# A change to a kernel

A Trainium2 kernel in raw Bass. Each change is traced through the code before it is run; then its result is given, and at the end why.

## The inputs

From the reference program:

~~~python
kernel_name = 'mk_vit_tower_d1_tok_img768_r4_8af5f6'
~~~

The reference program's inputs, by name, type and shape:

~~~text
x: float32 [32, 3, 96, 96]
L0_tok_proj_w: float32 [192, 768]
L0_tok_proj_b: float32 [192]
L0_attn_ww1: float32 [2304, 192]
L0_attn_ww2: float32 [192, 768]
L0_attn_bb2: float32 [192]
L0_attn_sx1: float32 []
L0_attn_zx1: float32 []
L0_attn_sw1: float32 []
L0_attn_zw1: float32 []
L0_attn_sq: float32 []
L0_attn_zq: float32 []
L0_attn_sk: float32 []
L0_attn_zk: float32 []
L0_attn_sa: float32 []
L0_attn_za: float32 []
L0_attn_sv: float32 []
L0_attn_zv: float32 []
L0_attn_sx2: float32 []
L0_attn_zx2: float32 []
L0_attn_sw2: float32 []
L0_attn_zw2: float32 []
L0_ffn_Wg: float32 [192, 4]
L0_ffn_bg: float32 [4]
L0_ffn_W1: float32 [4, 192, 768]
L0_ffn_b1: float32 [4, 768]
L0_ffn_W2: float32 [4, 768, 192]
L0_ffn_b2: float32 [4, 192]
~~~

## The kernel

This version passes the check below. Parts that the changes do not touch are left out, as marked.

~~~python
from contextlib import ExitStack
import concourse.bass as bass
from concourse import mybir
F32 = mybir.dt.float32
BF16 = mybir.dt.bfloat16
F16 = mybir.dt.float16
I16 = mybir.dt.int16
I32 = mybir.dt.int32
U32 = mybir.dt.uint32
ALU = mybir.AluOpType
ACT = mybir.ActivationFunctionType
AX = mybir.AxisListType
P = 128
ROUND = 1.5 * 2.0 ** 23
QMAX = 15.0
EPS = 1e-5
WSCALE = 64.0
YB = 4
NCONST = 3 + 4 + 3 + 4 + 12
X1, W1Q, QQ, KQ, AQ, VQ, X2, W2Q = range(8)
def vit_kernel(nc, patches_d, proj_w_d, proj_b_d, quant_d, ww1_d, ww2_d, bb2_d,
               gate_w_d, gate_b_d, w1_d, b1_d, w2_d, b2_d, out_d):
    _, TT, KE, _ = patches_d.shape
    T = TT * P
    E = proj_w_d.shape[2]
    EC = E // 2
    NTOK = 36
    IMGS = T // NTOK
    PAIRS = IMGS // 2
    HEADS, DH = 12, 64
    INNER = HEADS * DH
    HB = INNER // P
    _, NEXP, HM = b1_d.shape
    HID = HM * P
    CH = 288
    CI = CH // NTOK
    CHUNKS = T // CH
    PPC = PAIRS // CHUNKS
    HT = HEADS * NTOK
    TRI = 3
    TR = TRI * NTOK
    TRIS = HEADS // TRI
    G3 = HEADS // (2 * TRI)
    SG = 2 * TRIS
    SLOT_TILES = (T + NEXP * (P - 1)) // P
    SLOTS = SLOT_TILES * P
    ROW = 2 * E + 4
    QG, VG = HB // 2, PPC
    with ExitStack() as ctx:
        def sb(name, shape, dt=F32):
            return ctx.enter_context(nc.sbuf_tensor(name, shape, dt))
        def sem(name):
            return ctx.enter_context(nc.semaphore(name))
        def psum(name, shape):
            return ctx.enter_context(nc.psum_tensor(name, shape, F32))
        lin_bank = [psum(f"lin_bank{i}", [P, 2, 512]) for i in range(2)]
        score_bank = psum("score_bank", [P, 512])
        probT_bank = psum("probT_bank", [P, 512])
        head_bank = psum("head_bank", [P, 2, 512])
        proj_bank = score_bank[:, SG * NTOK:SG * NTOK + E]
        xnT_bank = head_bank[:, 0, 256:512]
        gate_bank = head_bank[:, 1, 256:256 + TT * 4]
        emb_bank = [head_bank[:, 0], head_bank[:, 1], lin_bank[1][:, 0], lin_bank[1][:, 1]]
        up_bank = [lin_bank[i // 2][:, i % 2] for i in range(4)]
        slotT_bank = [score_bank[:], probT_bank[:]]
        down_bank = [head_bank[:, 0], head_bank[:, 1]]
        patches = sb("patches", [P, TT, KE, P])
        proj_w = sb("proj_w", [P, KE, E])
        proj_b = sb("proj_b", [P, E])
        bb2 = sb("bb2", [P, E])
        quant = sb("quant", [P, 16])
        early = sb("early", [P, 6 * INNER])
        ww1 = early[0:EC].rearrange("p (c n) -> p c n", c=2)
        ww1q = sb("ww1q", [EC, 2, 3 * INNER], BF16)
        ww2 = sb("ww2", [P, HB, E])
        ww2q = sb("ww2q", [P, HB, E], BF16)
# ... lines 77 to 82 left out
        ident = sb("ident", [P, P])
        identb = sb("identb", [P, P], BF16)
        identh = sb("identh", [P, P], F16)
        before = sb("before", [P, P], BF16)
        ones = sb("ones", [P, P], BF16)
        row = sb("row", [P, TT, ROW])
        row16 = row[:].rearrange("p t n -> p (t n)").bitcast(F16).rearrange("p (t n) -> p t n", t=TT)
        blank = sb("blank", [P, ROW])
        stats = sb("stats", [P, 2, 6])
        mv = sb("mv", [P, TT, 2])
        veps = sb("veps", [P, TT])
        rstd = sb("rstd", [P, TT])
        rscale = sb("rscale", [P, TT])
        nhalf = sb("nhalf", [P, 1])
        xint = sb("xint", [P, 2, E], I16)
        xq = sb("xq", [P, TT, E], BF16)
        xqT = sb("xqT", [EC, 2, IMGS, DH], BF16)
        qkint = sb("qkint", [P, 2 * HB, CH], I16)
        QROW = G3 * CI * 4 * TR
        q = sb("q", [P, 2 * QROW + P - TR], BF16)
        q_slots = q[:, 0:2 * QROW].rearrange("p (b g i s n) -> p b g i s n", b=2, g=G3, i=CI, n=NTOK)
        k = sb("k", [P, 2, HB, CH], BF16)
        vint = sb("vint", [P, 2, INNER], I16)
        wint = vint
        VB = 2 * PPC - 1
# ... lines 108 to 159 left out
        slots_d = nc.dram_tensor("slots", (SLOTS, ROW), F32).ap()
# ... lines 161 to 168 left out
        pool_step, ident_ok, pad_ok, qpad_ok, blank_ok, const_ok, setup, scales_ok, psum_clear = map(sem, (
            "pool_step", "ident_ok", "pad_ok", "qpad_ok", "blank_ok", "const_ok", "setup", "scales_ok", "psum_clear"))
        w_int, w_quant, emb_ps, h_ok, stat_ok, aggr_ok, var_ok, rstd_ok, rscale_ok, norm_ok, xq_ok = map(sem, (
            "w_int", "w_quant", "emb_ps", "h_ok", "stat_ok", "aggr_ok", "var_ok", "rstd_ok", "rscale_ok",
            "norm_ok", "xq_ok"))
        hb_ok, xqT_ps, xqT_ok = map(sem, ("hb_ok", "xqT_ps", "xqT_ok"))
# ... lines 175 to 184 left out
        STEPS = PAIRS + 8
        def lin_groups(i):
            if i == -1:
                return [("q", 0, n) for n in range(QG)] + [("k", 0, n) for n in range(QG)]
            out = []
            c, r = divmod(i, PPC)
            if i < 2:
                out += [("v", 0, n) for n in range(i * VG // 2, (i + 1) * VG // 2)]
            if c + 1 < CHUNKS:
                if r == 0:
                    out += [("q", c + 1, n) for n in range(QG)]
                if r == 1:
                    out += [("k", c + 1, n) for n in range(QG)]
                if r >= 2:
                    out += [("v", c + 1, n) for n in range((r - 2) * VG // 2, (r - 1) * VG // 2)]
            return out
        def tiles_at(i, delay):
            return [t for t in range(TT) if i - delay == 4 + min(2 * t, t + TT - 2)]
# ... lines 203 to 207 left out
        SPLITS = [(1, e, c) for e in range(NEXP) for c in range(2)] + [(2, e, c) for e in range(NEXP) for c in range(2)]
        def split_views(n):
            which, e, c = SPLITS[n]
            if which == 1:
                return w1f[:, e, c], w1[:, e, 0, c], w1[:, e, 1, c]
            ms = slice(c * HM // 2, (c + 1) * HM // 2)
            return w2f[:, e, ms], w2[:, e, ms, 0], w2[:, e, ms, 1]
        WCH = [(s, c) for s in range(3) for c in range(2)] + [(3, c) for c in range(2)]
        def weight_views(n):
            s, c = WCH[n]
            if s < 3:
                cols = slice(s * INNER, (s + 1) * INNER)
                return W1Q, ww1[:, c, cols], wint[0:EC, n % 2], ww1q[:, c, cols]
            ms = slice(c * HB // 2, (c + 1) * HB // 2)
            return W2Q, ww2[:, ms], wint[:, n % 2, 0:HB // 2 * E].rearrange("p (m n) -> p m n", n=E), ww2q[:, ms]
        def groups(x):
            return x.rearrange("p (h n) -> p h n", n=NTOK)
        block = ctx.enter_context(nc.Block())
        @block.sync
        def _(sp):
            sp.dma_start(quant[:], quant_d.partition_broadcast(P)).then_inc(quant_in, 16)
            sp.dma_start(proj_w[:], proj_w_d).then_inc(proj_in, 16)
            for t in range(TT):
                sp.dma_start(patches[:, t], patches_d[:, t]).then_inc(patch_in[t], 16)
                if t == 0:
                    sp.dma_start(proj_b[:], proj_b_d.partition_broadcast(P)).then_inc(bias_in, 16)
                    sp.dma_start(bb2[:], bb2_d.partition_broadcast(P)).then_inc(bb2_in, 16)
                if t == 2:
                    sp.dma_start(ww1, ww1_d).then_inc(ww1_in, 16)
            sp.dma_start(ww2[:], ww2_d).then_inc(ww2_in, 16)
            sp.dma_start(gate_w[:], gate_w_d).then_inc(gate_in, 16)
            sp.dma_start(gate_b[:], gate_b_d.partition_broadcast(P)).then_inc(gate_in, 16)
# ... lines 240 to 246 left out
            for e in range(NEXP):
                sp.wait_ge(wlo_ok, 2 * e + 2)
                sp.dma_start(w2f[:, e], w2_d[:, e]).then_inc(w2_in[e], 16)
            sp.wait_ge(wlo_ok, len(SPLITS))
            sp.wait_ge(scattered, 16 * TT)
            for j in range(SLOT_TILES):
                sp.dma_start(xs[:, j], slots_d[j * P:(j + 1) * P, :]).then_inc(xs_in[j], 16)
        @block.gpsimd
        def _(pool):
            gp = nc.gpsimd
            steps = [0]
            def step(ins):
                steps[0] += 1
                ins.then_inc(pool_step, 1)
                pool.wait_ge(pool_step, steps[0])
            step(gp.memset(ident[:], 0.0))
            step(gp.affine_select(out=ident[:], in_=ident[:], compare_op=ALU.not_equal, fill=1.0, base=0,
                                  pattern=[[-1, P]], channel_multiplier=1))
            gp.tensor_copy(identb[:], ident[:]).then_inc(ident_ok, 1)
            gp.tensor_copy(identh[:], ident[:]).then_inc(ident_ok, 1)
            gp.memset(nhalf[:], -0.5).then_inc(ident_ok, 1)
            gp.memset(xqT[:], 0.0).then_inc(pad_ok, 1)
            pool.wait_ge(ident_ok, 3)
            for t in range(3):
                pool.wait_ge(var_ok, t + 1)
                gp.tensor_tensor(rstd[:, t:t + 1], veps[:, t:t + 1], nhalf[:], ALU.pow).then_inc(rstd_ok, 1)
            gp.memset(q[:].bitcast(U32), 0).then_inc(qpad_ok, 1)
            for t in range(3, TT):
                pool.wait_ge(var_ok, t + 1)
                gp.tensor_tensor(rstd[:, t:t + 1], veps[:, t:t + 1], nhalf[:], ALU.pow).then_inc(rstd_ok, 1)
            pool.wait_ge(bb2_in, 16)
            for t in range(TT):
                pool.wait_ge(norm_ok, t + 1)
                gp.tensor_tensor(row[:, t, 0:E], row[:, t, 0:E], bb2[:], ALU.add).then_inc(hb_ok, 1)
            step(gp.memset(blank[:, 0:2 * E], 0.0))
            gp.iota(blank[:, 2 * E:ROW].bitcast(I32), pattern=[[0, 4]], base=T, channel_multiplier=1).then_inc(blank_ok, 1)
            gp.iota(row[:, :, 2 * E:ROW].bitcast(I32), pattern=[[P, TT], [0, 4]], base=0,
                    channel_multiplier=1).then_inc(blank_ok, 1)
            step(gp.memset(before[:], 1.0))
            gp.affine_select(out=before[:], in_=before[:], compare_op=ALU.is_gt, fill=0.0, base=0,
                             pattern=[[1, P]], channel_multiplier=-1).then_inc(const_ok, 1)
            gp.memset(ones[:], 1.0).then_inc(const_ok, 1)
            gp.memset(onehot[:, TT], 0.0).then_inc(const_ok, 1)
            for e in range(NEXP):
                gp.memset(prio[:, e:e + 1], float(NEXP - e)).then_inc(const_ok, 1)
                if e:
                    gp.memset(earlier[:, e, 0:e], 1.0).then_inc(const_ok, 1)
                gp.memset(earlier[:, e, e:], 0.0).then_inc(const_ok, 1)
            for j in range(SLOT_TILES):
                gp.memset(tile_no[:, j:j + 1], float(j)).then_inc(const_ok, 1)
            for t in range(TT):
                pool.wait_ge(var_ok, TT + t + 1)
                gp.tensor_tensor(rstd[:, t:t + 1], veps[:, t:t + 1], nhalf[:], ALU.pow).then_inc(rstd_ok, 1)
            pool.wait_ge(blank_out, 16 * SLOT_TILES)
            pool.wait_ge(xlo_ok, TT)
            pool.wait_ge(xhi_ok, TT)
            pool.wait_ge(slot_ok, 1)
            for t in range(TT):
                gp.indirect_dma_start(out=slots_d, out_offset=bass.IndirectOffsetOnAxis(ap=slot[:, t:t + 1], axis=0),
                                      in_=row[:, t, :], in_offset=None,
                                      bounds_check=SLOTS - 1, oob_is_err=False).then_inc(scattered, 16)
            for j in range(SLOT_TILES):
                pool.wait_ge(y_ok, j + 1)
                gp.indirect_dma_start(out=out_d, out_offset=bass.IndirectOffsetOnAxis(
                                          ap=xs[:, j, 2 * E:2 * E + 1].bitcast(I32), axis=0),
                                      in_=yo[:, j % YB, :], in_offset=None,
                                      bounds_check=T - 1, oob_is_err=False).then_inc(stored[j % YB], 16)
            for b in range(YB):
                pool.wait_ge(stored[b], 16 * (SLOT_TILES // YB))
        @block.scalar
        def _(act):
            a = nc.scalar
            def weights(n):
                s, w, wi, _ = weight_views(n)
                if n >= 2:
                    act.wait_ge(w_quant, n - 1)
                a.activation(wi, w, ACT.Copy, scale=inv[0:w.shape[0], s:s + 1]).then_inc(w_int, 1)
            def tokens_T(c):
                act.wait_ge(xqT_ps, c + 1)
                off = c * CH % P
                src = score_bank[0:EC, :].bitcast(BF16)[:, 0:2 * 3 * P].rearrange("p (c n) -> p c n", c=2)
                a.copy(xqT[:, :, c * CI:(c + 1) * CI, 0:NTOK],
                       src[:, :, off:off + CH].rearrange("p c (i n) -> p c i n", n=NTOK)).then_inc(xqT_ok, 1)
            def linear(x):
                kind, c, n = x
                j = lin_no[x]
                bank = lin_bank[j % 2]
                act.wait_ge(lin_ps, j + 1)
                if kind == "v":
                    p = c * PPC + n
                    if p == 0:
                        act.wait_ge(w_quant, len(WCH))
                    if p >= 2:
                        act.wait_ge(v_ok, p - 1)
                    a.activation(vint[:, p % 2].rearrange("p (s n) -> p s n", s=2), bank[:, :, 0:INNER // 2],
                                 ACT.Copy, scale=rv).then_inc(lin_int, 1)
                    return
                m = 2 * n
                if kind == "k":
                    m += HB
                if c >= 1 and n == 0:
                    act.wait_ge(q_ok if kind == "q" else k_ok, 4 * c if kind == "q" else c)
                a.activation(qkint[:, m:m + 2], bank[:, :, 0:CH], ACT.Copy,
                             scale=rq if kind == "q" else rk).then_inc(lin_int, 1)
            act.wait_ge(scales_ok, 1)
            act.wait_ge(ww1_in, 16)
            act.wait_ge(pad_ok, 1)
            for n in range(len(WCH)):
                if n == 6:
                    act.wait_ge(ww2_in, 16)
                weights(n)
                if n in (5, 7):
                    tokens_T((n - 5) // 2)
            for x in lin_groups(-1):
                linear(x)
            for c in range(2, CHUNKS):
                tokens_T(c)
            for i in range(STEPS):
                if 1 <= i <= len(SPLITS):
                    if i == 1:
                        act.wait_ge(w1_in, 16)
                    which, e, _ = SPLITS[i - 1]
                    if which == 2:
                        act.wait_ge(w2_in[e], 16)
                    w, whi, _ = split_views(i - 1)
                    a.activation(whi, w, ACT.Copy, scale=WSCALE).then_inc(whi_ok, 1)
                if i < PAIRS:
                    b = i % 2
                    act.wait_ge(dif_ok, i + 1)
                    if i >= 2:
                        act.wait_ge(aint_ok, i - 1)
                    a.activation(ex[0:TR, b], dif[0:TR, b], ACT.Exp, scale=cexp[0:TR]).then_inc(ex_ok, 1)
                for x in lin_groups(i)[:1]:
                    linear(x)
                p = i - 2
                if 0 <= p < PAIRS:
                    act.wait_ge(o_ps, p + 1)
                    if p >= 4 and p % 2 == 0:
                        act.wait_ge(o_ok, p // 2 - 1)
                    dst = oint[:, p // 2 % 2, :, (p % 2) * 2 * NTOK:(p % 2 + 1) * 2 * NTOK]
                    a.activation(dst.rearrange("p m (r n) -> p r m n", r=2),
                                 head_bank[:, :, 0:HB * NTOK].rearrange("p r (m n) -> p r m n", m=HB),
                                 ACT.Copy, scale=ro).then_inc(o_int, 1)
                for x in lin_groups(i)[1:]:
                    linear(x)
                for t in tiles_at(i, 2):
                    act.wait_ge(xn_ok, t + 1)
                    a.copy(row16[:, t, 2 * E:3 * E], xn[:, t % 2]).then_inc(xhi_ok, 1)
                p = i - 1
                if 0 <= p < PAIRS:
                    act.wait_ge(aT_ps, p + 1)
                    if p >= 2:
                        act.wait_ge(o_ps, p - 1)
                    a.copy(aT[:, p % 2], probT_bank[:, 0:HT // 2].bitcast(BF16)).then_inc(aT_ok, 1)
                for t in tiles_at(i, 3):
                    act.wait_ge(xnT_ps, t + 1)
                    if t >= 2:
                        act.wait_ge(gate_ps, t - 1)
                    a.copy(xnT[:, t % 2], xnT_bank[0:EC].rearrange(
                        "p (c n) -> p c n", c=2)).then_inc(xnT_ok, 1)
            act.wait_ge(const_ok, 1)
            a.activation(warm[:], nhalf[0:1], ACT.Gelu)
            act.wait_ge(b12_in, 32)
            act.wait_ge(expert_ok, 1)
            experts = [act.value_load(expert[0:1, j:j + 1], min_val=0, max_val=NEXP - 1) for j in range(SLOT_TILES)]
            for j, e in enumerate(experts):
                for m in range(HM):
                    n = j * HM + m
                    act.wait_ge(up_ps, n + 1)
                    if j >= 2 and m == 0:
                        act.wait_ge(glo_ok, j - 1)
                    a.activation(g[:, j % 2, m], up_bank[n % 4][:, 0:P], ACT.Gelu, scale=1.0 / WSCALE,
                                 bias=b1[:, bass.ds(e, 1), m]).then_inc(g_ok, 1)
        @block.vector
        def _(dve):
            d = nc.vector
            steps = [0]
            def step(ins):
                steps[0] += 1
                ins.then_inc(setup, 1)
                dve.wait_ge(setup, steps[0])
            def mul(out, x, y):
                step(d.tensor_tensor(out, x, y, ALU.mult))
            d.memset(score_bank[:], 0.0).then_inc(psum_clear, 1)
            d.memset(probT_bank[:], 0.0).then_inc(psum_clear, 1)
            dve.wait_ge(quant_in, 16)
            scl, zero = quant[:, 0:8], quant[:, 8:16]
            step(d.reciprocal(inv[:], scl))
            step(d.tensor_scalar(zr[:], zero, ROUND, ROUND, ALU.add, ALU.subtract))
            step(d.tensor_scalar(lo[:], zr[:], -1.0, None, ALU.mult))
            step(d.tensor_scalar(hi[:], zr[:], -1.0, QMAX, ALU.mult, ALU.add))
            mul(sxw, scl[:, X1:X1 + 1], scl[:, W1Q:W1Q + 1])
            mul(rq, sxw, inv[:, QQ:QQ + 1])
            mul(rk, sxw, inv[:, KQ:KQ + 1])
            mul(rv, sxw, inv[:, VQ:VQ + 1])
            mul(tmp, scl[:, QQ:QQ + 1], scl[:, KQ:KQ + 1])
# ... lines 443 to 447 left out
            def clip(out, x, s, n=P, base=0):
                return d.tensor_scalar(out, x, lo[base:base + n, s:s + 1], hi[base:base + n, s:s + 1],
                                       ALU.max, ALU.min)
            def weights(n):
                s, w, wi, wq = weight_views(n)
                dve.wait_ge(w_int, n + 1)
                clip(wq, wi, s, w.shape[0]).then_inc(w_quant, 1)
            def moments(t, n):
                d.bn_stats(stats[:, n % 2], row[:, t, 0:E]).then_inc(stat_ok, 1)
            def variance(t, n):
                dve.wait_ge(stat_ok, n + 1)
                d.bn_aggr(mv[:, t], stats[:, n % 2]).then_inc(aggr_ok, 1)
            def guard(t, n):
                dve.wait_ge(aggr_ok, n + 1)
                d.tensor_scalar(veps[:, t:t + 1], mv[:, t, 1:2], EPS, None, ALU.add).then_inc(var_ok, 1)
            def quant_tokens(t):
                dve.wait_ge(rstd_ok, t + 1)
                d.tensor_tensor(rscale[:, t:t + 1], rstd[:, t:t + 1], inv[:, X1:X1 + 1], ALU.mult).then_inc(rscale_ok, 1)
                dve.wait_ge(rscale_ok, t + 1)
                d.tensor_scalar(xint[:, t % 2], row[:, t, 0:E], mv[:, t, 0:1], rscale[:, t:t + 1],
                                ALU.subtract, ALU.mult).then_inc(norm_ok, 1)
                dve.wait_ge(norm_ok, t + 1)
                clip(xq[:, t], xint[:, t % 2], X1).then_inc(xq_ok, 1)
            def linear(x):
                kind, c, n = x
                dve.wait_ge(lin_int, lin_no[x] + 1)
                if kind == "q":
                    if c >= 2:
                        dve.wait_ge(s_ps, (c - 1) * PPC)
                    if c == 0:
                        dve.wait_ge(qpad_ok, 1)
                    for g in range(G3):
                        for upper in range(2):
                            rows = slice(DH * upper, DH * upper + DH)
                            clip(q_slots[rows, c % 2, g, :, upper:upper + 11:5], qkint[rows, TRI * g:TRI * (g + 1)].rearrange(
                                     "p t (i n) -> p i t n", n=NTOK), QQ, DH, DH * upper).then_inc(q_ok, 1)
                elif kind == "k":
                    if c >= 2:
                        dve.wait_ge(s_ps, (c - 1) * PPC)
                    clip(k[:, c % 2], qkint[:, HB:2 * HB], KQ).then_inc(k_ok, 1)
                else:
                    p = c * PPC + n
                    if p >= VB:
                        dve.wait_ge(o_ps, p - VB + 1)
                    clip(v[:, p % VB], vint[:, p % 2], VQ).then_inc(v_ok, 1)
            def clips_of(i):
                return [x for x in lin_groups(i) if x[0] == "v" or x[2] == QG - 1]
            for t in range(TT):
                dve.wait_ge(emb_ps, t + 1)
                if t == 0:
                    dve.wait_ge(bias_in, 16)
                d.tensor_tensor(row[:, t, 0:E], emb_bank[t % 4][:, 0:E], proj_b[:], ALU.add).then_inc(h_ok, 1)
                dve.wait_ge(h_ok, t + 1)
                moments(t, t)
                variance(t, t)
                guard(t, t)
                if t >= 1:
                    quant_tokens(t - 1)
                if t >= 2 and t - 2 < len(WCH):
                    weights(t - 2)
            quant_tokens(TT - 1)
            for n in range(TT - 2, len(WCH)):
                weights(n)
            for x in clips_of(-1):
                linear(x)
            for i in range(STEPS):
                new, old = i < PAIRS, 0 <= i - 1 < PAIRS
                b, p = i % 2, i - 1
                ob = p % 2
                for t in tiles_at(i, 1):
                    dve.wait_ge(pr_ps, t + 1)
                if new:
                    dve.wait_ge(s_ps, i + 1)
                    d.tensor_reduce(mx[0:TR, b], groups(score_bank[0:TR, 0:SG * NTOK]), AX.X, ALU.max).then_inc(mx_ok, 1)
                if old:
                    dve.wait_ge(ex_ok, p + 1)
                    d.tensor_reduce(den[0:TR, ob], groups(ex[0:TR, ob]), AX.X, ALU.add).then_inc(den_ok, 1)
                if new:
                    dve.wait_ge(mx_ok, i + 1)
                    if i >= 2:
                        dve.wait_ge(ex_ok, i - 1)
                    d.tensor_tensor(groups(dif[0:TR, b]), groups(score_bank[0:TR, 0:SG * NTOK]),
                                    mx[0:TR, b].unsqueeze(2).to_broadcast([TR, SG, NTOK]),
                                    ALU.subtract).then_inc(dif_ok, 1)
                for t in tiles_at(i, 1):
                    dve.wait_ge(hb_ok, t + 1)
                    d.scalar_tensor_tensor(row[:, t, 0:E], proj_bank, so, row[:, t, 0:E],
                                           ALU.mult, ALU.add).then_inc(h2_ok, 1)
                n = i - 4
                if n >= 0 and n % 2 == 0 and n // 2 < PAIRS // 2:
                    n //= 2
                    dve.wait_ge(o_int, 2 * n + 2)
                    clip(oT[:, :, n * 4 * NTOK:(n + 1) * 4 * NTOK], oint[:, n % 2], X2).then_inc(o_ok, 1)
                if old:
                    dve.wait_ge(den_ok, p + 1)
                    d.tensor_scalar(dens[0:TR, ob], den[0:TR, ob], scl[0:TR, AQ:AQ + 1], None,
                                    ALU.mult).then_inc(dens_ok, 1)
                clipped = clips_of(i - 1) if i else []
                values = [x for x in clipped if x[0] == "v"]
                for x in values[:1]:
                    linear(x)
                if old:
                    dve.wait_ge(dens_ok, p + 1)
# ... lines 551 to 577 left out
                for t in tiles_at(i, 2):
                    dve.wait_ge(rstd_ok, TT + t + 1)
                    if t >= 2:
                        dve.wait_ge(xnT_ps, t - 1)
# ... lines 582 to 589 left out
            def rstep(ins):
                routed[0] += 1
                ins.then_inc(route, 1)
                dve.wait_ge(route, routed[0])
            def each_expert(x, n=TT):
                return x.unsqueeze(2).to_broadcast([P, n, NEXP])
            def each_tile(x, n=TT):
                return x.unsqueeze(1).to_broadcast([P, n, NEXP])
# ... lines 598 to 620 left out
            rstep(d.tensor_reduce(expert_f[:], started[:], AX.X, ALU.add))
            d.tensor_scalar(expert[:], expert_f[:], -1.0, None, ALU.add).then_inc(expert_ok, 1)
            def slots_T(j):
                dve.wait_ge(slotT_ps, j + 1)
                if j >= 3:
                    dve.wait_ge(up_ps, (j - 2) * HM)
                d.tensor_copy(xT[:, j % 3], slotT_bank[j % 2][0:EC, 0:2 * P].bitcast(F16).rearrange(
                    "p (s n) -> p s n", s=4)).then_inc(slotT_ok, 1)
            def finish(j):
                e = experts[j]
                d.tensor_tensor(hres[:, j % 2], xs[:, j, 0:E], b2[:, bass.ds(e, 1), :].rearrange("p e n -> p (e n)"),
                                ALU.add).then_inc(res_ok, 1)
                dve.wait_ge(res_ok, 2 * j + 1)
                dve.wait_ge(down_ps, j + 1)
                d.scalar_tensor_tensor(hres[:, j % 2], down_bank[j % 2][:, E:2 * E], 1.0 / WSCALE, hres[:, j % 2],
                                       ALU.mult, ALU.add).then_inc(res_ok, 1)
                dve.wait_ge(res_ok, 2 * j + 2)
                if j >= YB:
                    dve.wait_ge(stored[j % YB], 16 * (j // YB))
                d.scalar_tensor_tensor(yo[:, j % YB], down_bank[j % 2][:, 0:E], 1.0 / WSCALE, hres[:, j % 2],
                                       ALU.mult, ALU.add).then_inc(y_ok, 1)
            dve.wait_ge(expert_ok, 1)
            experts = [dve.value_load(expert[0:1, j:j + 1], min_val=0, max_val=NEXP - 1) for j in range(SLOT_TILES)]
# ... lines 644 to 651 left out
                dve.wait_ge(ghi_ok, j + 1)
                d.tensor_tensor(gs[:, j % 2, 1], g[:, j % 2], gs[:, j % 2, 0], ALU.subtract).then_inc(glo_ok, 1)
                if j + 2 < SLOT_TILES:
                    slots_T(j + 2)
                if j >= 1:
                    finish(j - 1)
            finish(SLOT_TILES - 1)
        @block.tensor
        def _(pe):
            mm = nc.tensor.matmul
            def embed(t):
                pe.wait_ge(patch_in[t], 16)
                if t >= 4:
                    pe.wait_ge(h_ok, t - 3)
                for kc in range(KE):
                    last = mm(emb_bank[t % 4][:, 0:E], patches[:, t, kc], proj_w[:, kc], start=kc == 0, stop=kc == KE - 1)
                last.then_inc(emb_ps, 1)
            def tokens_T(c):
                pe.wait_ge(xq_ok, c * CH // P + 3)
                if c >= 1:
                    pe.wait_ge(xqT_ok, c)
                out = score_bank[0:EC, :].bitcast(BF16)[:, 0:2 * 3 * P].rearrange("p (c n) -> p c n", c=2)
                for x in range(3):
                    t = c * CH // P + x
                    for h in range(2):
                        last = nc.tensor.transpose(out[:, h, x * P:(x + 1) * P], xq[:, t, h * EC:(h + 1) * EC], identb[:])
                last.then_inc(xqT_ps, 1)
            def linear(x):
                kind, c, n = x
                j = lin_no[x]
                bank = lin_bank[j % 2]
                if j >= 2:
                    pe.wait_ge(lin_int, j - 1)
                if n == 0:
                    pe.wait_ge(xqT_ok, c + 1)
                    pe.wait_ge(w_quant, {"q": 2, "k": 4, "v": 6}[kind])
                for half in range(2):
                    for kc in range(2):
                        if kind == "v":
                            p, w0 = c * PPC + n, 2 * INNER + half * INNER // 2
                            last = mm(bank[:, half, 0:INNER // 2], xqT[:, kc, 2 * p:2 * p + 2, :].rearrange("p i n -> p (i n)"),
                                      ww1q[:, kc, w0:w0 + INNER // 2], start=kc == 0, stop=kc == 1)
                        else:
                            m = 2 * n + half + (HB if kind == "k" else 0)
                            last = mm(bank[:, half, 0:CH], ww1q[:, kc, m * P:(m + 1) * P],
                                      xqT[:, kc, c * CI:(c + 1) * CI, 0:NTOK], start=kc == 0, stop=kc == 1)
                last.then_inc(lin_ps, 1)
            def scores(p):
                c, r = divmod(p, PPC)
                if r == 0:
                    pe.wait_ge(q_ok, 4 * c + 4)
                    pe.wait_ge(k_ok, c + 1)
                for par in range(2):
                    i = 2 * r + par
                    cols = slice(i * NTOK, (i + 1) * NTOK)
                    for g in range(G3):
                        for tri in range(2):
                            s0 = ((par * G3 + g) * 2 + tri) * NTOK
                            for x in range(2):
                                part = 2 * tri + x
                                q0 = ((c % 2 * G3 + g) * CI + i) * 4 * TR + part * TR
                                last = mm(score_bank[:, s0:s0 + NTOK], q[:, q0:q0 + P],
                                          k[:, c % 2, TRI * g + tri + x, cols], start=x == 0, stop=x == 1)
                last.then_inc(s_ps, 1)
            def probs_T(p):
                pe.wait_ge(aq_ok, p + 1)
                if p >= 1:
                    pe.wait_ge(aT_ok, p)
                dst = probT_bank[:, 0:HT // 2].bitcast(BF16)
                for n in range(TRIS):
                    for par in range(2):
                        sg = par * TRIS + n
                        last = nc.tensor.transpose(dst[64 * par:64 * par + NTOK, n * TR:(n + 1) * TR],
                                                   aq[0:TR, p % 2, sg * NTOK:(sg + 1) * NTOK], identb[0:TR, 0:TR])
                last.then_inc(aT_ps, 1)
            def attend(p):
                pe.wait_ge(aT_ok, p + 1)
                pe.wait_ge(v_ok, p + 1)
                if p >= 1:
                    pe.wait_ge(o_int, p)
                for t in tiles_at(p + 1, 3):
                    pe.wait_ge(xnT_ok, t + 1)
                for m in range(HB):
                    for hp in range(2):
                        for par in range(2):
                            rows = slice(64 * par, 64 * par + NTOK)
                            h = 2 * m + hp
                            last = mm(head_bank[64 * hp:64 * hp + 64, par, m * NTOK:(m + 1) * NTOK],
                                      v[rows, p % VB, h * DH:(h + 1) * DH],
                                      aT[rows, p % 2, h * NTOK:(h + 1) * NTOK], start=True, stop=True)
                last.then_inc(o_ps, 1)
            def project(t):
                if t >= 1:
                    pe.wait_ge(h2_ok, t)
                pe.wait_ge(dif_ok, min(5 + 2 * t, PAIRS))
                pe.wait_ge(o_ok, -(-(t + 1) * P // (4 * NTOK)))
                pe.wait_ge(w_quant, len(WCH))
                for m in range(HB):
                    last = mm(proj_bank, oT[:, m, t * P:(t + 1) * P], ww2q[:, m], start=m == 0,
                              stop=m == HB - 1)
                last.then_inc(pr_ps, 1)
            def norm_T(t):
                if t >= 1:
                    pe.wait_ge(xnT_ok, t)
                pe.wait_ge(xn_ok, t + 1)
                for c in range(2):
                    last = nc.tensor.transpose(xnT_bank[0:EC, c * P:(c + 1) * P],
                                               xn[:, t % 2, c * EC:(c + 1) * EC], ident[:])
                last.then_inc(xnT_ps, 1)
            def gate(t):
                pe.wait_ge(xnT_ok, t + 1)
                pe.wait_ge(gate_in, 32)
                for c in range(2):
                    last = mm(gate_bank[:, t * NEXP:(t + 1) * NEXP], xnT[:, t % 2, c], gate_w[:, c],
                              start=c == 0, stop=c == 1)
                last.then_inc(gate_ps, 1)
            pe.wait_ge(proj_in, 16)
            pe.wait_ge(psum_clear, 2)
            for t in range(5):
                embed(t)
            pe.wait_ge(ident_ok, 3)
            tokens_T(0)
            for t in range(5, 7):
                embed(t)
            tokens_T(1)
            for t in range(7, TT):
                embed(t)
            pe.wait_ge(h_ok, TT)
            for x in lin_groups(-1):
                linear(x)
            tokens_T(2)
            tokens_T(3)
            pe.wait_ge(xqT_ok, CHUNKS)
            scores(0)
            for i in range(STEPS):
                if i + 1 < PAIRS:
                    pe.wait_ge(dif_ok, i + 1)
                    for t in tiles_at(i, 1):
                        pe.wait_ge(h2_ok, t + 1)
                    scores(i + 1)
                for x in lin_groups(i)[:1]:
                    linear(x)
                for t in tiles_at(i, 0):
                    project(t)
                if 0 <= i - 2 < PAIRS:
                    attend(i - 2)
                for x in lin_groups(i)[1:]:
                    linear(x)
                if 0 <= i - 1 < PAIRS:
                    probs_T(i - 1)
                if tiles_at(i, 4) + tiles_at(i, 3):
                    pe.wait_ge(o_int, min(i - 1, PAIRS))
                for t in tiles_at(i, 4):
                    gate(t)
                for t in tiles_at(i, 3):
                    norm_T(t)
            pe.wait_ge(onehot_ok, 1)
            pe.wait_ge(const_ok, NCONST)
            pe.wait_ge(xnT_ok, TT)
            count = lin_bank[0][:, 0, 0:(TT + 1) * NEXP]
            mm(count, before[:], onehot[:].rearrange("p t e -> p (t e)"), start=True, stop=False)
            for t in range(TT):
                last = mm(count[:, (t + 1) * NEXP:].rearrange("p (t e) -> p t e", e=NEXP), ones[:],
                          onehot[:, t:t + 1].to_broadcast([P, TT - t, NEXP]), start=False, stop=t == TT - 1)
            last.then_inc(count_ps, 1)
            def slots_T(j):
                pe.wait_ge(xs_in[j], 16)
                if j >= 2:
                    pe.wait_ge(slotT_ok, j - 1)
                out = slotT_bank[j % 2][0:EC, 0:2 * P].bitcast(F16).rearrange("p (s n) -> p s n", s=4)
                for s in range(4):
                    last = nc.tensor.transpose(out[:, s], xs16[:, j, 2 * E + s * EC:2 * E + (s + 1) * EC], identh[:])
                last.then_inc(slotT_ps, 1)
            PARTS = [(0, 0), (0, 1), (1, 0)]
            def up(j, e):
                pe.wait_ge(slotT_ok, j + 1)
                for m in range(HM):
                    n = j * HM + m
                    if n >= 4:
                        pe.wait_ge(g_ok, n - 3)
                    for x, (sw, sx) in enumerate(PARTS):
                        for c in range(2):
                            last = mm(up_bank[n % 4][:, 0:P], w1[:, bass.ds(e, 1), sw, c, m * P:(m + 1) * P].rearrange(
                                          "p e n -> p (e n)"), xT[:, j % 3, 2 * sx + c],
                                      start=x == 0 and c == 0, stop=x == 2 and c == 1)
                    last.then_inc(up_ps, 1)
            def down(j, e):
                pe.wait_ge(glo_ok, j + 1)
                if j >= 2:
                    pe.wait_ge(y_ok, j - 1)
                for m in range(HM):
                    we = w2[:, bass.ds(e, 1), m].rearrange("p e s n -> p (e s n)")
                    mm(down_bank[j % 2][:, 0:2 * E], gs[:, j % 2, 0, m], we, start=m == 0, stop=False)
                    last = mm(down_bank[j % 2][:, 0:E], gs[:, j % 2, 1, m], we[:, 0:E], start=False, stop=m == HM - 1)
                last.then_inc(down_ps, 1)
            pe.wait_ge(wlo_ok, len(SPLITS))
            pe.wait_ge(expert_ok, 1)
            experts = [pe.value_load(expert[0:1, j:j + 1], min_val=0, max_val=NEXP - 1) for j in range(SLOT_TILES)]
# ... lines 850 to 858 left out
_OUT = ((32, 36, 192), "float32")
def kernel(**inputs):
# ... lines 861 to 876 left out
    def rows(w, r):
        return w.reshape(w.shape[0] // r, r, w.shape[1]).transpose(1, 0, 2)
# ... lines 879 to 895 left out
    for name, arr in arrays.items():
        sent[f"in_{name}"] = np.ascontiguousarray(arr)
        args.append(nc.dram_tensor(f"in_{name}", arr.shape, mybir.dt.from_np(arr.dtype), kind="ExternalInput").ap())
    args.append(nc.dram_tensor("out_0", (tok, emb), F32, kind="ExternalOutput").ap())
# ... lines 900 to 903 left out
~~~

## The check

Each version is built for the chip and then run in the instruction-level simulator with its race detector on. The run must end, and the outputs must be finite and agree with the reference within bounds. A version can fail by a data race, a semaphore race, a deadlock, NaN or inf, wrong values, a read of memory that it has not written, or a refusal by the build. The simulator fills memory that was never written with NaN and refuses most reads of bytes that still belong to an earlier tile. The race detector takes semaphore waits and drains, with what follows from them, as order. Queue order serves between TensorE's matmuls and transposes, except in the row-tile case below; on another engine it does not order a compute instruction's write after an earlier compute instruction's read, whatever the distance. It also counts as data races, when nothing orders them, two engines on one PSUM bank and 32-partition quadrant, reads included; two matmuls from different row tiles of one tiling mode into one bank and quadrant; and two Pool instructions in which different Q7 cores both read or both write the same 16 partitions, the cores being counted from each operand's start partition. A wait on an engine's compute instruction covers its earlier compute instructions. Most reads of SBUF or PSUM bytes last written under another tensor's name are refused, padding included.

## Change 1, to the kernel above

~~~diff
--- before.py
+++ after.py
@@ -60,7 +60,8 @@
         proj_bank = score_bank[:, SG * NTOK:SG * NTOK + E]
         xnT_bank = head_bank[:, 0, 256:512]
         gate_bank = head_bank[:, 1, 256:256 + TT * 4]
-        emb_bank = [head_bank[:, 0], head_bank[:, 1], lin_bank[1][:, 0], lin_bank[1][:, 1]]
+        emb_bank = [head_bank[:, 0], head_bank[:, 1], probT_bank[:]]
+        xqT_bank = [score_bank, score_bank, probT_bank, probT_bank]
         up_bank = [lin_bank[i // 2][:, i % 2] for i in range(4)]
         slotT_bank = [score_bank[:], probT_bank[:]]
         down_bank = [head_bank[:, 0], head_bank[:, 1]]
@@ -266,12 +267,9 @@
             gp.tensor_copy(identh[:], ident[:]).then_inc(ident_ok, 1)
             gp.memset(nhalf[:], -0.5).then_inc(ident_ok, 1)
             gp.memset(xqT[:], 0.0).then_inc(pad_ok, 1)
+            gp.memset(q[:].bitcast(U32), 0).then_inc(qpad_ok, 1)
             pool.wait_ge(ident_ok, 3)
-            for t in range(3):
-                pool.wait_ge(var_ok, t + 1)
-                gp.tensor_tensor(rstd[:, t:t + 1], veps[:, t:t + 1], nhalf[:], ALU.pow).then_inc(rstd_ok, 1)
-            gp.memset(q[:].bitcast(U32), 0).then_inc(qpad_ok, 1)
-            for t in range(3, TT):
+            for t in range(TT):
                 pool.wait_ge(var_ok, t + 1)
                 gp.tensor_tensor(rstd[:, t:t + 1], veps[:, t:t + 1], nhalf[:], ALU.pow).then_inc(rstd_ok, 1)
             pool.wait_ge(bb2_in, 16)
@@ -324,7 +322,7 @@
             def tokens_T(c):
                 act.wait_ge(xqT_ps, c + 1)
                 off = c * CH % P
-                src = score_bank[0:EC, :].bitcast(BF16)[:, 0:2 * 3 * P].rearrange("p (c n) -> p c n", c=2)
+                src = xqT_bank[c][0:EC, :].bitcast(BF16)[:, 0:2 * 3 * P].rearrange("p (c n) -> p c n", c=2)
                 a.copy(xqT[:, :, c * CI:(c + 1) * CI, 0:NTOK],
                        src[:, :, off:off + CH].rearrange("p c (i n) -> p c i n", n=NTOK)).then_inc(xqT_ok, 1)
             def linear(x):
@@ -351,16 +349,19 @@
             act.wait_ge(scales_ok, 1)
             act.wait_ge(ww1_in, 16)
             act.wait_ge(pad_ok, 1)
-            for n in range(len(WCH)):
-                if n == 6:
-                    act.wait_ge(ww2_in, 16)
+            for n in range(4):
                 weights(n)
-                if n in (5, 7):
-                    tokens_T((n - 5) // 2)
-            for x in lin_groups(-1):
+            tokens_T(0)
+            weights(4)
+            for x in lin_groups(-1)[:QG]:
                 linear(x)
-            for c in range(2, CHUNKS):
-                tokens_T(c)
+            weights(5)
+            for x in lin_groups(-1)[QG:]:
+                linear(x)
+            tokens_T(1)
+            act.wait_ge(ww2_in, 16)
+            weights(6)
+            weights(7)
             for i in range(STEPS):
                 if 1 <= i <= len(SPLITS):
                     if i == 1:
@@ -389,6 +390,9 @@
                                  ACT.Copy, scale=ro).then_inc(o_int, 1)
                 for x in lin_groups(i)[1:]:
                     linear(x)
+                if i == 0:
+                    tokens_T(2)
+                    tokens_T(3)
                 for t in tiles_at(i, 2):
                     act.wait_ge(xn_ok, t + 1)
                     a.copy(row16[:, t, 2 * E:3 * E], xn[:, t % 2]).then_inc(xhi_ok, 1)
@@ -460,12 +464,14 @@
             def guard(t, n):
                 dve.wait_ge(aggr_ok, n + 1)
                 d.tensor_scalar(veps[:, t:t + 1], mv[:, t, 1:2], EPS, None, ALU.add).then_inc(var_ok, 1)
-            def quant_tokens(t):
+            def token_scale(t):
                 dve.wait_ge(rstd_ok, t + 1)
                 d.tensor_tensor(rscale[:, t:t + 1], rstd[:, t:t + 1], inv[:, X1:X1 + 1], ALU.mult).then_inc(rscale_ok, 1)
+            def round_tokens(t):
                 dve.wait_ge(rscale_ok, t + 1)
                 d.tensor_scalar(xint[:, t % 2], row[:, t, 0:E], mv[:, t, 0:1], rscale[:, t:t + 1],
                                 ALU.subtract, ALU.mult).then_inc(norm_ok, 1)
+            def clip_tokens(t):
                 dve.wait_ge(norm_ok, t + 1)
                 clip(xq[:, t], xint[:, t % 2], X1).then_inc(xq_ok, 1)
             def linear(x):
@@ -496,20 +502,28 @@
                 dve.wait_ge(emb_ps, t + 1)
                 if t == 0:
                     dve.wait_ge(bias_in, 16)
-                d.tensor_tensor(row[:, t, 0:E], emb_bank[t % 4][:, 0:E], proj_b[:], ALU.add).then_inc(h_ok, 1)
+                d.tensor_tensor(row[:, t, 0:E], emb_bank[t % 3][:, 0:E], proj_b[:], ALU.add).then_inc(h_ok, 1)
+                if t >= 1:
+                    token_scale(t - 1)
                 dve.wait_ge(h_ok, t + 1)
                 moments(t, t)
+                if t >= 1:
+                    round_tokens(t - 1)
                 variance(t, t)
+                if t >= 1:
+                    clip_tokens(t - 1)
                 guard(t, t)
-                if t >= 1:
-                    quant_tokens(t - 1)
-                if t >= 2 and t - 2 < len(WCH):
+                if t >= 2:
                     weights(t - 2)
-            quant_tokens(TT - 1)
+                if t == 6:
+                    linear(lin_groups(-1)[QG - 1])
+                if t == 7:
+                    linear(lin_groups(-1)[2 * QG - 1])
+            token_scale(TT - 1)
+            round_tokens(TT - 1)
+            clip_tokens(TT - 1)
             for n in range(TT - 2, len(WCH)):
                 weights(n)
-            for x in clips_of(-1):
-                linear(x)
             for i in range(STEPS):
                 new, old = i < PAIRS, 0 <= i - 1 < PAIRS
                 b, p = i % 2, i - 1
@@ -661,16 +675,16 @@
             mm = nc.tensor.matmul
             def embed(t):
                 pe.wait_ge(patch_in[t], 16)
-                if t >= 4:
-                    pe.wait_ge(h_ok, t - 3)
+                if t >= 3:
+                    pe.wait_ge(h_ok, t - 2)
                 for kc in range(KE):
-                    last = mm(emb_bank[t % 4][:, 0:E], patches[:, t, kc], proj_w[:, kc], start=kc == 0, stop=kc == KE - 1)
+                    last = mm(emb_bank[t % 3][:, 0:E], patches[:, t, kc], proj_w[:, kc], start=kc == 0, stop=kc == KE - 1)
                 last.then_inc(emb_ps, 1)
             def tokens_T(c):
                 pe.wait_ge(xq_ok, c * CH // P + 3)
                 if c >= 1:
                     pe.wait_ge(xqT_ok, c)
-                out = score_bank[0:EC, :].bitcast(BF16)[:, 0:2 * 3 * P].rearrange("p (c n) -> p c n", c=2)
+                out = xqT_bank[c][0:EC, :].bitcast(BF16)[:, 0:2 * 3 * P].rearrange("p (c n) -> p c n", c=2)
                 for x in range(3):
                     t = c * CH // P + x
                     for h in range(2):
@@ -717,6 +731,8 @@
                 pe.wait_ge(aq_ok, p + 1)
                 if p >= 1:
                     pe.wait_ge(aT_ok, p)
+                else:
+                    pe.wait_ge(xqT_ok, CHUNKS)
                 dst = probT_bank[:, 0:HT // 2].bitcast(BF16)
                 for n in range(TRIS):
                     for par in range(2):
@@ -767,21 +783,19 @@
                 last.then_inc(gate_ps, 1)
             pe.wait_ge(proj_in, 16)
             pe.wait_ge(psum_clear, 2)
-            for t in range(5):
+            for t in range(TT):
                 embed(t)
-            pe.wait_ge(ident_ok, 3)
-            tokens_T(0)
-            for t in range(5, 7):
-                embed(t)
-            tokens_T(1)
-            for t in range(7, TT):
-                embed(t)
-            pe.wait_ge(h_ok, TT)
-            for x in lin_groups(-1):
-                linear(x)
-            tokens_T(2)
-            tokens_T(3)
-            pe.wait_ge(xqT_ok, CHUNKS)
+                if t == 4:
+                    pe.wait_ge(ident_ok, 3)
+                    tokens_T(0)
+                if t == 5:
+                    for x in lin_groups(-1)[:QG]:
+                        linear(x)
+                if t == 6:
+                    for x in lin_groups(-1)[QG:]:
+                        linear(x)
+                    tokens_T(1)
+            pe.wait_ge(xqT_ok, 2)
             scores(0)
             for i in range(STEPS):
                 if i + 1 < PAIRS:
@@ -799,6 +813,10 @@
                     linear(x)
                 if 0 <= i - 1 < PAIRS:
                     probs_T(i - 1)
+                if i == 0:
+                    pe.wait_ge(h_ok, TT)
+                    tokens_T(2)
+                    tokens_T(3)
                 if tiles_at(i, 4) + tiles_at(i, 3):
                     pe.wait_ge(o_int, min(i - 1, PAIRS))
                 for t in tiles_at(i, 4):
~~~

### Trace

1. Hunks in order.
   - `emb_bank` goes from four banks (two head, two linear) to three: head 0, head 1, `probT_bank`. `xqT_bank` is added: chunks 0 and 1 use `score_bank`, chunks 2 and 3 use `probT_bank`.
   - Pool: the `q` memset (`qpad_ok`) moves before the `rstd` loop, which becomes one loop.
   - ACT: `tokens_T` reads `xqT_bank[c]`. Weights, tokens and linears are re-interleaved, and `tokens_T(2)`, `tokens_T(3)` move into `i == 0`.
   - DVE: `quant_tokens` is split in three and interleaved. The first q and k clips move to t=6 and t=7. `emb_bank[t % 3]` is read.
   - PE: `embed` waits for `h_ok` t-2. Embeds, tokens and linears are interleaved. `scores(0)` follows `xqT_ok` 2. `probs_T(0)` waits `xqT_ok` CHUNKS. `tokens_T(2)` and `tokens_T(3)` run at i=0 after `h_ok` TT.

2. Sizes: T=1152, TT=9, E=192, EC=96, PAIRS=16, CHUNKS=4, PPC=4, HB=6, QG=3, G3=2, HT=432, 8 weight chunks. No SBUF grows.

3. Embed rotation. `embed(3)` rewrites head 0 after `h_ok` 1, the read of tile 0; `embed(5)` rewrites `probT_bank` after `h_ok` 3, the read of tile 2; `embed(8)` waits for 6, the read of tile 5. The first `probT_bank` write, `embed(2)`, follows `pe.wait_ge(psum_clear, 2)`. The three are distinct banks, so the DVE read of one does not meet the PE write of another.

4. Does the new order deadlock? ACT `weights(2)` and `weights(3)` need `w_quant` 1 and 2, from DVE at t=2 and t=3. `tokens_T(0)` needs `xq_ok` 3, from `clip_tokens(2)` at t=3, and PE reaches it after `embed(4)`, which needs `h_ok` 2. DVE t=5 needs `embed(5)`, which needs `h_ok` 3. ACT `weights(4)` needs `w_quant` 3, from t=4. PE q linears need `xqT_ok` 1, `w_quant` 2, and `lin_int` 1 for j=2; ACT gives that after `weights(4)`. `embed(6)` follows, so DVE t=6 proceeds: `weights(4)`, then the q clip on `lin_int` 3.

5. Continuing: k linears need `w_quant` 4, from DVE t=5, and j=5 needs `lin_int` 4, from ACT after `weights(5)`, which itself needs `w_quant` 4. `tokens_T(1)` needs `xq_ok` 2+3=5, from `clip_tokens(4)` at t=5. `embed(7)` then releases DVE t=7: `weights(5)`, then the k clip on `lin_int` 6. ACT `weights(6)` and `weights(7)` need `w_quant` 5 and 6, met at t=6 and t=7. DVE t=8 does `weights(6)`, and the tail loop does `weights(7)`. No cycle. The definition of `lin_no` is left out (partly left out: kernel); the numbers assume `lin_groups` order, which the changed code still follows.

6. Late tokens. PE at i=0 runs v0, v1, then q of chunk 1, which needs `xqT_ok` 2, already held. `tokens_T(2)` needs `xq_ok` 4+3=7 and `tokens_T(3)` needs 6+3=9; ACT copies both after the same linears. Chunk 2 is first used by the q linear at i=4, which waits `xqT_ok` 3. ACT writes image columns that the other chunks' matmuls do not read. The order closes on both sides.

7. Could the split quantiser race on DVE? `round_tokens(t)` rewrites `xint[t % 2]`, read by `clip_tokens(t-2)`. Its wait, `rscale_ok` t+1, is on `token_scale(t)`, issued one trip later than that clip, and a wait on an instruction covers earlier ones. `stats[t % 2]` is rewritten after the wait on `h_ok` t+1, which is issued after `variance(t-2)`. `mv`, `rscale` and `veps` are per tile. Pool's bias add to `row` still waits `norm_ok`. Clean.

8. The `q` memset on Pool now comes first; DVE clips still wait `qpad_ok`, and PE reads after `q_ok` 4. `score_bank`: `scores(0)` waits `xqT_ok` 2, so ACT has finished reading both token chunks. `head_bank` is first reused by `attend(0)` at i=2, after `h_ok` 9. No conflict.

9. `probT_bank` ordering: `embed(8)`, DVE read, `h_ok` 9, `tokens_T(2)`, ACT copy, `tokens_T(3)` after `xqT_ok` 3, `probs_T(0)` after `xqT_ok` 4. All ordered. What remains is the content: DVE's `d.memset(probT_bank[:], 0.0)` used to leave zeros in rows that `probs_T` never writes. Which rows are those, and who reads them?

10. `probs_T` writes partitions `64 * par:64 * par + NTOK`, that is 0–35 and 64–99. ACT then does `a.copy(aT[:, p % 2], probT_bank[:, 0:HT // 2].bitcast(BF16))` on all 128 partitions, 216 fp32 words taken as 432 bf16. Rows 36–63 now hold the `tokens_T(3)` transposes (rows 0–95, 768 bf16 columns): clipped integers, finite.

11. Rows 100–127 are different: `tokens_T` stops at row 95 and `probs_T` at row 99. They hold the fp32 result of `embed(8)` in columns 0–191. Reading each word as two bf16 makes its low mantissa half a bf16 number. Such a half has exponent bits all ones about once in 256. With 28×192=5376 halves, about 21 inf or NaN values are expected. The first aT copy at i=1 reads them, and so does each later one, since nothing rewrites those rows in this phase.

12. Do they reach the output? `attend` contracts `rows = slice(64 * par, 64 * par + NTOK)`, at most row 99, for both `v` and `aT`. So the output values stay correct, while non-finite numbers pass through an ACT read of PSUM and a write of `aT`. The check names NaN or inf as a failure, "on the way" among its outcomes. The Trainium skill does not say how the simulator tests intermediates.

13. Weighing: deadlock, race and semaphore checks all close. The lost zero fill in rows 100–127 of `probT_bank` makes NaN or inf nearly certain in the first `aT` copy, on every schedule. The doubt is whether unused rows count. The forecast is non-finite values on the way.

Verdict before the run: it produces NaN or inf (chance of passing: 25 in 100).

### Result

The version produced NaN or inf.

~~~text
NonfiniteError: probT_bank has 20 nan elements, 0.03616898148148148%
~~~

## Trying a fix

Step 11 found it: 20 is near its estimate of 21, and 20 over 0.036169% gives 55296 = 128 × 432, the whole `aT` copy. The repair must keep rows 100–127 out of that read; bounding the copy does so while `emb_bank` keeps its rotation.

~~~diff
--- before.py
+++ after.py
@@ -402,5 +402,5 @@
                     if p >= 2:
                         act.wait_ge(o_ps, p - 1)
-                    a.copy(aT[:, p % 2], probT_bank[:, 0:HT // 2].bitcast(BF16)).then_inc(aT_ok, 1)
+                    a.copy(aT[0:64 + NTOK, p % 2], probT_bank[0:64 + NTOK, 0:HT // 2].bitcast(BF16)).then_inc(aT_ok, 1)
                 for t in tiles_at(i, 3):
                     act.wait_ge(xnT_ps, t + 1)
~~~

The copy now reads rows 0–99. `probs_T` writes 0–35 and 64–99, and `tokens_T(3)` leaves finite bf16 integers in 36–63, across all 432 columns. `attend` reads `aT` no higher than row 99, so the uncopied rows have no printed reader. No wait or count changes. The remaining risk is a left-out reader of `aT`, or a race that the early stop hid in the reordered startup; neither looks likely. Chance of passing: 88 in 100.

The patched version passed the check.

The run confirms that bounding the `aT` copy clears the non-finite read, with no second fault behind it that this check finds; the patched version was not run on a chip. By the printed code no output depended on the rows that are no longer copied, so the patch removes the read that the check refuses and changes no result; it quiets the check rather than mending a fault that a chip would meet. It adds no wait, and the rotation of `emb_bank` stays. It gives up the copy of rows 100–127 into `aT`, and those rows of `probT_bank` still hold fp32. Zeroing them between the last embedding's read and `probs_T(0)`, properly ordered, would also do, so the repair did not have to keep those rows out of the read, as was said before the run.

## Why change 1 failed

A non-finite value that a ScalarE copy reads fails this check, even in rows that no printed matmul uses; the rule comes from the message, which names `probT_bank`, not an output. Before the change, embeddings stayed in `head_bank` and `lin_bank`, and the `probT_bank` memset protected the rows above 99. Only the checker objects, by the printed code: `attend` contracts rows 0–35 and 64–99. A chip was not run.

The trace in hindsight. Steps 10 and 11 decided it, and they hold. The result settles step 12's doubt, a guess until then: unused rows count. Step 12 is false where it says that the check names "on the way" among its outcomes: the printed check says only that NaN or inf fails, and it is the message that shows an intermediate counts.

Step 7 is false in "issued one trip later than that clip". `token_scale(t)` runs in trip t+1 (after the loop for the last tile) and `clip_tokens(t-2)` in trip t-1, so two trips apart; the wait still covers the clip.

Steps 4 and 5 assumed the left-out `lin_no`, as step 5 says. The patched version passed, so the reordered startup hid no second fault from this check.

To carry over. When a PSUM bank is reused across dtypes, list the partitions each writer covers against those the later reader's view covers. Fp32 left in the remaining rows, read as bf16 by such a copy, can give NaN, and this checker refuses it even if no matmul uses it.
